# Key-tile load tracking: semaphores rotated per load part, with per-part waits in the transposes

A Trainium2 kernel in raw Bass, reviewed for correctness before it was run.

## The reference

~~~python
import numpy as np
import jax
import jax.numpy as jnp
def _softmax(x, axis=-1):
    return jax.nn.softmax(x, axis=axis)
def _gelu(x):
    return jax.nn.gelu(x, approximate=True)
def _silu(x):
    return jax.nn.silu(x)
def _sigmoid(x):
    return jax.nn.sigmoid(x)
def _layernorm(x, axis=-1, eps=1e-05):
    m = jnp.mean(x, axis=axis, keepdims=True)
    v = jnp.var(x, axis=axis, keepdims=True)
    return (x - m) / jnp.sqrt(v + eps)
def _scatter_add(tgt, idx, src, axis=0):
    return tgt.at[idx].add(src)
def _segment_sum(src, seg, n):
    return jax.ops.segment_sum(src, seg, n)
kernel_name = 'mk_rec_standalone_d1_rec_r8_ef249e'
def setup_inputs(seed: int=0):
    np.random.seed(seed)
    _w = jnp.asarray
    def _rec_inputs():
        import jax
        import jax.numpy as jnp
        _rk = jax.random.key(seed)
        r_q = -9.80646e-05 + 1.00041 * jax.random.normal(jax.random.fold_in(_rk, 1), (2048, 128), jnp.float32)
        r_k = -9.97791e-05 + 0.999858 * jax.random.normal(jax.random.fold_in(_rk, 2), (2048, 200, 128), jnp.float32)
        r_mask = jax.random.randint(jax.random.fold_in(_rk, 3), (2048, 200), 0, 2, jnp.int32)
        return (r_q, r_k, r_mask)
    r_q, r_k, r_mask = _rec_inputs()
    def _L0_rec_setup():
        import jax, jax.numpy as jnp
        import numpy as np
        B, L, D, H = (512, 200, 128, 64)
        NEG = -1000000000.0
        key = jax.random.key(seed)
        ks = jax.random.split(key, 6)
        q = jax.random.normal(ks[0], (B, D), dtype=jnp.float32)
        k = jax.random.normal(ks[1], (B, L, D), dtype=jnp.float32)
        mask = jax.random.randint(ks[2], (B, L), 0, 2, dtype=jnp.int32)
        W1 = jax.random.normal(ks[3], (4 * D, H), dtype=jnp.float32) * (1.0 / np.sqrt(4 * D))
        b1 = jnp.zeros((H,), dtype=jnp.float32)
        alpha = jnp.full((1,), 0.25, dtype=jnp.float32)
        W2 = jax.random.normal(ks[4], (H, 1), dtype=jnp.float32) * (1.0 / np.sqrt(H))
        b2 = jnp.zeros((1,), dtype=jnp.float32)
        return {'q': q, 'k': k, 'mask': mask, 'W1': W1, 'b1': b1, 'alpha': alpha, 'W2': W2, 'b2': b2}
    _L0_rec_all = _L0_rec_setup()
    _L0_rec_in = {k: v for k, v in _L0_rec_all.items() if k in ('W1', 'b1', 'alpha', 'W2', 'b2')}
    del _L0_rec_all
    return {'r_q': r_q, 'r_k': r_k, 'r_mask': r_mask, 'L0_rec_W1': _L0_rec_in['W1'], 'L0_rec_b1': _L0_rec_in['b1'], 'L0_rec_alpha': _L0_rec_in['alpha'], 'L0_rec_W2': _L0_rec_in['W2'], 'L0_rec_b2': _L0_rec_in['b2']}
def reference(r_q, r_k, r_mask, L0_rec_W1, L0_rec_b1, L0_rec_alpha, L0_rec_W2, L0_rec_b2):
    import jax
    import jax.numpy as jnp
    def _L0_rec_ref(q, k, mask, W1, b1, alpha, W2, b2):
        import jax, jax.numpy as jnp
        import numpy as np
        B, L, D, H = (512, 200, 128, 64)
        NEG = -1000000000.0
        qe = jnp.broadcast_to(q[:, None, :], k.shape)
        feat = jnp.concatenate([qe, k, qe - k, qe * k], axis=-1)
        h = feat @ W1 + b1
        h = jnp.where(h >= 0, h, alpha[0] * h)
        a = (h @ W2 + b2)[..., 0]
        a = jnp.where(mask == 0, jnp.float32(NEG), a)
        w = jax.nn.softmax(a, axis=-1)
        return jnp.einsum('bl,bld->bd', w, k)
    y = _L0_rec_ref(r_q, r_k, r_mask, L0_rec_W1, L0_rec_b1, L0_rec_alpha, L0_rec_W2, L0_rec_b2)
    return y
_drawn_inputs = setup_inputs
def setup_inputs(seed=0):
    import zlib
    import numpy as np
    out = dict(_drawn_inputs(seed))
    spreads = {'L0_rec_b1': (0.0, 0.275)}
    factors = {}
    for name, (base, spread) in spreads.items():
        noise = np.random.default_rng([zlib.crc32(name.encode()), seed]).standard_normal(out[name].shape)
        drawn = base * np.exp(spread * noise) if base else spread * noise
        out[name] = jnp.asarray(drawn.astype(out[name].dtype))
    for name, factor in factors.items():
        out[name] = (out[name] * factor).astype(out[name].dtype)
    return out
~~~

## The kernel before

This version failed with a semaphore race:

~~~text
SemaphoreRace: SP (I-71) waits for semaphore $100 keys_in0 >= 16, which can be met by SP (I-66) (incremented it to 16) and also by SP (I-69) (incremented it to 64): on hardware the wait may pass after either.
~~~

~~~python
from contextlib import ExitStack
import concourse.bass as bass
from concourse import mybir
F32 = mybir.dt.float32
I32 = mybir.dt.int32
ALU = mybir.AluOpType
ACT = mybir.ActivationFunctionType
AX_X = mybir.AxisListType.X
P = 128
B, L, D, H = 2048, 200, 128, 64
SUB = 16
KP = P // SUB
J = L // KP
TILES = B // SUB
GT = 4
GROUPS = TILES // GT
SLOTS = 10
LAG = 6
AHEAD = SLOTS - LAG - 1
STEPS = TILES + LAG + 2
QUADS = 4
QP = P // QUADS
HALF_Q = QP // 2
BQ = SUB // QUADS
CD = D // QP
HALVES = 2
PAIRS = 4
TBUF = 3
CUTS = [0, 6, 12, 18, J]
PIECES = len(CUTS) - 1
LOAD_CUTS = [0, 3, 6, 9, 12, 15, 18, 21, J]
PARTS = len(LOAD_CUTS) - 1
WINDOW = 4
HEAD_J = 12
HSETS = 3
NEG = -1000000000.0
def ge(eng, sem, value):
    if value > 0:
        eng.wait_ge(sem, value)
def attention_pooling(nc, r_q, r_k, r_mask, W1, b1, alpha, W2, b2, out):
    k_tiles = r_k.rearrange("(n b) (i j) d -> n (b i) (j d)", b=SUB, i=KP)
    mask_rows = r_mask.rearrange("(g s c w) l -> g c s w l", s=GT, c=QUADS, w=BQ)
    out_rows = out.rearrange("(g s c w) d -> g c s w d", s=GT, c=QUADS, w=BQ)
    q_rows = r_q.rearrange("(t y a w) d -> a y t (w d)", y=QP, a=QUADS, w=BQ)
    w1_rows = W1.rearrange("(f x) h -> x f h", x=QP)
    probs_dram = nc.dram_tensor("probs_scratch", [2, P, L], F32, kind="Internal").ap()
    probs_tiles = probs_dram.rearrange("x (c h s w) (i j) -> x h s c (w i) j", c=QUADS, h=2, s=GT, i=KP)[:, 0]
    with ExitStack() as ctx:
        def sb(name, shape, dt=F32):
            return ctx.enter_context(nc.sbuf_tensor(name, shape, dt))
        def ps(name, shape):
            return ctx.enter_context(nc.psum_tensor(name, shape, F32))
        def sem(name):
            return ctx.enter_context(nc.semaphore(name))
        keys = sb("keys", [P, SLOTS, J * D])
        keysT = sb("keysT", [P, TBUF, J * P])
        weff = sb("weff", [P, 2, BQ, CD, H])
        act = sb("act", [P, HALVES, QUADS, L])
        masks = sb("masks", [P, 2, L], I32)
        logits = sb("logits", [P, L])
        expd = sb("expd", [P, 2, L])
        probs_k = sb("probs_k", [P, 2, GT, J])
        pool_w = sb("pool_w", [P, 2, J, SUB])
        parts = sb("parts", [P, GT, D])
        pooled = sb("pooled", [P, 2, D])
        neg_max = sb("neg_max", [P, 1])
        exp_sum = sb("exp_sum", [P, 2])
        inv_sum = sb("inv_sum", [P, 2])
        own_b = sb("own_b", [P, SUB])
        quad_b = sb("quad_b", [P, SUB])
        place = sb("place", [P, GT, P])
        neg = sb("neg", [P, L])
        nshift = sb("nshift", [P, GROUPS])
        qX = sb("qX", [P, TILES, BQ, CD])
        wq = sb("wq", [P, CD, H])
        wk = sb("wk", [P, CD, H])
        al = sb("al", [P, 1])
        al1 = sb("al1", [P, 1])
        sgn2 = sb("sgn2", [P, 1])
        sgn = sb("sgn", [P, 1])
        wp = sb("wp", [P, CD, H])
        b1s = sb("b1s", [P, 1])
        b1c = sb("b1c", [P, 1])
        b2c = sb("b2c", [P, 1])
        w2c = sb("w2c", [P, 1])
        w2win = sb("w2win", [P, 2 * HALF_Q - 2])
        biast = sb("biast", [P, TILES, HALVES, QUADS])
        hP = ps("hP", [P, 6, 512])
        scoreP = ps("scoreP", [P, 512])
        poolP = ps("poolP", [P, 512])
        keys_in = [sem(f"keys_in{x}") for x in range(SLOTS)]
        mask_in = [sem(f"mask_in{x}") for x in range(2)]
        q_in = sem("q_in")
        w1_in = sem("w1_in")
        params_in = sem("params_in")
        consts_base = sem("consts_base")
        consts_done = sem("consts_done")
        zeroed = sem("zeroed")
        fold = sem("fold")
        qx_done = sem("qx_done")
        bias_mm = sem("bias_mm")
        bias_done = sem("bias_done")
        shift_mm = sem("shift_mm")
        keysT_done = sem("keysT_done")
        weffq_done = sem("weffq_done")
        weff_done = sem("weff_done")
        main_done = sem("main_done")
        t_done = sem("t_done")
        act_done = sem("act_done")
        score_done = sem("score_done")
        logits_ready = sem("logits_ready")
        scores_read = sem("scores_read")
        max_done = sem("max_done")
        exp_done = sem("exp_done")
        inv_done = sem("inv_done")
        probs_out = sem("probs_out")
        probs_in = [sem(f"probs_in{x}") for x in range(2 * GT)]
        poolw_done = sem("poolw_done")
        part_done = sem("part_done")
        parts_done = sem("parts_done")
        pooled_done = sem("pooled_done")
        pooled_moved = sem("pooled_moved")
        out_done = [sem(f"out_done{x}") for x in range(2)]
        w1 = act[:].rearrange("p k a l -> p (k a l)")[:, 0:4 * CD * H].rearrange("p (f c h) -> p f c h", f=4, c=CD)
        bias = keysT[:, 2, 0:TILES * HALVES * QUADS].rearrange("p (n k a) -> p n k a", k=HALVES, a=QUADS)
        q_sb = keys[:, SLOTS - 1, 0:B // P * D]
        block = ctx.enter_context(nc.Block())
        @block.sync
        def _(sp):
            def load_part(n, x):
                n_, x_ = (n, x - WINDOW) if x >= WINDOW else (n - 1, x - WINDOW + PARTS)
                if n_ >= 0:
                    sp.wait_ge(keys_in[n_ % SLOTS], (n_ // SLOTS * PARTS + x_ + 1) * 16)
                at = slice(LOAD_CUTS[x] * D, LOAD_CUTS[x + 1] * D)
                sp.dma_start(keys[:, n % SLOTS, at], k_tiles[n][:, at]).then_inc(keys_in[n % SLOTS], 16)
            def load_keys(n):
                for x in range(PARTS):
                    load_part(n, x)
            def load_mask(g):
                for c in range(QUADS):
                    sp.dma_start(masks[QP * c:QP * c + HALF_Q, g % 2, :],
                                 mask_rows[g, c]).then_inc(mask_in[g % 2], 16)
            sp.dma_start(al[:], alpha.rearrange("(a b) -> a b", b=1).broadcast_to([P, 1])).then_inc(params_in, 16)
            sp.dma_start(b2c[:], b2.rearrange("(a b) -> a b", b=1).broadcast_to([P, 1])).then_inc(params_in, 16)
            for r in range(2):
                sp.dma_start(b1c[H * r:H * r + H, :], b1.rearrange("(a b) -> a b", b=1)).then_inc(params_in, 16)
                sp.dma_start(w2c[H * r:H * r + H, :], W2).then_inc(params_in, 16)
            for a in range(QUADS):
                sp.dma_start(q_sb[QP * a:QP * a + QP, :].rearrange("y (t e) -> y t e", e=BQ * D),
                             q_rows[a]).then_inc(q_in, 16)
            for a in range(QUADS):
                sp.dma_start(w1[QP * a:QP * a + QP].rearrange("x f c h -> x (f c) h"),
                             w1_rows).then_inc(w1_in, 16)
            load_keys(0)
            for n in range(1, SLOTS):
                if n == 3:
                    sp.wait_ge(zeroed, 1)
                    load_mask(0)
                    load_mask(1)
                if n == SLOTS - 1:
                    sp.wait_ge(qx_done, 1)
                load_keys(n)
            for n in range(STEPS):
                for x in range(PARTS):
                    if SLOTS <= n + AHEAD < TILES:
                        if x == 0:
                            sp.wait_ge(part_done, n + AHEAD - SLOTS + 1)
                        load_part(n + AHEAD, x)
                    g = (n - 0) // GT - 1
                    if n % GT == 0 and x == 5 and 0 <= g < GROUPS:
                        sp.wait_ge(exp_done, g + 1)
                        ge(sp, poolw_done, (g - 1) * GT)
                        sp.dma_start(probs_dram[g % 2], expd[:, g % 2, :]).then_inc(probs_out, 16)
                    g = (n - 1) // GT - 1
                    if n % GT == 1 and x == 1 and 0 <= g < GROUPS:
                        sp.wait_ge(probs_out, (g + 1) * 16)
                        for t in range(GT):
                            sp.dma_start(probs_k[:, g % 2, t, :], probs_tiles[g % 2, t]
                                         ).then_inc(probs_in[GT * (g % 2) + t], 16)
                    g = n // GT - 1
                    if n % GT == 1 and x == PARTS // 2 and 0 <= g < GROUPS - 2:
                        sp.wait_ge(scores_read, g + 1)
                        load_mask(g + 2)
                m = n - 1 - LAG
                if m % GT == GT - 1 and 0 <= m < TILES:
                    g = m // GT
                    sp.wait_ge(pooled_moved, g + 1)
                    for c in range(QUADS):
                        sp.dma_start(out_rows[g, c], pooled[QP * c:QP * c + HALF_Q, g % 2, :]
                                     ).then_inc(out_done[g % 2], 16)
            for x in range(2):
                sp.wait_ge(out_done[x], 16 * QUADS * (GROUPS // 2))
        @block.gpsimd
        def _(pool):
            g_ = nc.gpsimd
            def weights(n):
                ge(pool, weff_done, n)
                ge(pool, main_done, PAIRS * (n - 1))
                g_.tensor_tensor(weff[:, n % 2, :, :, :], qX[:, n, :, :].unsqueeze(3).broadcast_to([P, BQ, CD, H]),
                                 wp[:].unsqueeze(1).broadcast_to([P, BQ, CD, H]), ALU.mult
                                 ).then_inc(weffq_done, 1)
                pool.wait_ge(weffq_done, n + 1)
                g_.tensor_tensor(weff[:, n % 2, :, :, :], weff[:, n % 2, :, :, :],
                                 wk[:].unsqueeze(1).broadcast_to([P, BQ, CD, H]), ALU.add
                                 ).then_inc(weff_done, 1)
            g_.memset(own_b[:], 1.0).then_inc(consts_base, 1)
            g_.memset(quad_b[:], 0.0).then_inc(consts_base, 1)
            g_.memset(place[:], 0.0).then_inc(consts_base, 1)
            pool.wait_ge(fold, 7)
            pool.wait_ge(qx_done, 1)
            weights(0)
            pool.wait_ge(consts_base, 3)
            g_.affine_select(out=own_b[:], in_=own_b[:], compare_op=ALU.is_ge, fill=0.0, base=0,
                             pattern=[[-KP, SUB]], channel_multiplier=1).then_inc(consts_base, 1)
            pool.wait_ge(consts_base, 4)
            g_.affine_select(out=own_b[:], in_=own_b[:], compare_op=ALU.is_ge, fill=0.0, base=KP - 1,
                             pattern=[[KP, SUB]], channel_multiplier=-1).then_inc(consts_base, 1)
            for c in range(QUADS):
                pool.wait_ge(consts_base, 5 + c)
                g_.affine_select(out=quad_b[:], in_=quad_b[:], compare_op=ALU.not_equal, fill=1.0,
                                 base=-QP * c, pattern=[[-1, SUB]], channel_multiplier=1
                                 ).then_inc(consts_base, 1)
            pool.wait_ge(consts_base, 5 + QUADS)
            for t in range(GT):
                g_.tensor_copy(place[:, t, :].rearrange("p (c z) -> p c z", c=QUADS)[:, :, BQ * t:BQ * t + BQ],
                               quad_b[:].rearrange("p (c w) -> p c w", c=QUADS)).then_inc(consts_done, 1)
            for n in range(STEPS):
                if n + 1 < TILES:
                    weights(n + 1)
                m = n + 1 - LAG
                if 0 <= m < TILES:
                    g, t = m // GT, m % GT
                    pool.wait_ge(probs_in[GT * (g % 2) + t], (g // 2 + 1) * 16)
                    ge(pool, part_done, m - 1)
                    g_.tensor_tensor(pool_w[:, m % 2, :, :],
                                     probs_k[:, g % 2, t, :].unsqueeze(2).broadcast_to([P, J, SUB]),
                                     own_b[:].unsqueeze(1).broadcast_to([P, J, SUB]), ALU.mult
                                     ).then_inc(poolw_done, 1)
        @block.scalar
        def _(act_e):
            a_ = nc.scalar
            def scale_pair(p):
                if not 0 <= p < PAIRS * TILES:
                    return
                n, k, pair = p // PAIRS, p // 2 % 2, p % 2
                act_e.wait_ge(main_done, p + 1)
                if pair == 0:
                    ge(act_e, score_done, HALVES * (n - 1) + k + 1)
                for a in (2 * pair, 2 * pair + 1):
                    a_.activation(act[:, k, a, :], hP[:, 2 * (p % HSETS) + a % 2, 0:L], ACT.Identity,
                                  bias=biast[:, n, k, a:a + 1], scale=al[:]).then_inc(t_done, 1)
            def fill(g):
                a_.activation(logits[:], neg[:], ACT.Identity, bias=nshift[:, g:g + 1]).then_inc(logits_ready, 1)
            a_.preload_act_table(ACT.Exp)
            act_e.wait_ge(bias_done, QUADS + 1)
            for n in range(STEPS):
                m = n - 1 - LAG
                if 0 <= m < TILES:
                    act_e.wait_ge(part_done, m + 1)
                    ge(act_e, pooled_done, m // GT)
                    a_.activation(parts[:, m % GT, :], poolP[:, 0:D], ACT.Copy).then_inc(parts_done, 1)
                scale_pair(PAIRS * n - 1)
                scale_pair(PAIRS * n)
                if n == 0:
                    act_e.wait_ge(fold, 11)
                    fill(0)
                g = n // GT - 1
                if n % GT == 0 and 0 <= g < GROUPS:
                    act_e.wait_ge(max_done, g + 1)
                    ge(act_e, probs_out, (g - 1) * 16)
                    ge(act_e, inv_done, g - 1)
                    a_.activation(expd[:, g % 2, :], logits[:], ACT.Exp, bias=neg_max[:],
                                  accum_out=exp_sum[:, g % 2:g % 2 + 1]).then_inc(exp_done, 1)
                    if g + 1 < GROUPS:
                        act_e.wait_ge(exp_done, g + 1)
                        fill(g + 1)
                if m % GT == GT - 1 and 0 <= m < TILES:
                    g = m // GT
                    act_e.wait_ge(pooled_done, g + 1)
                    act_e.wait_ge(inv_done, g + 1)
                    ge(act_e, out_done[g % 2], g // 2 * 16 * QUADS)
                    a_.activation(pooled[:, g % 2, :], poolP[:, D:2 * D], ACT.Copy,
                                  scale=inv_sum[:, g % 2:g % 2 + 1]).then_inc(pooled_moved, 1)
                scale_pair(PAIRS * n + 1)
                scale_pair(PAIRS * n + 2)
        @block.vector
        def _(dve):
            v_ = nc.vector
            def transpose_piece(n, piece):
                if n >= TILES:
                    return
                if piece == 0:
                    dve.wait_ge(keys_in[n % SLOTS], (n // SLOTS + 1) * 16 * PARTS)
                    ge(dve, main_done, PAIRS * (n + 1 - TBUF))
                j0, j1 = CUTS[piece:piece + 2]
                v_.transpose(keysT[:, n % TBUF, j0 * D:j1 * D], keys[:, n % SLOTS, j0 * D:j1 * D]).then_inc(keysT_done, 1)
            def activate(p):
                if not 0 <= p < PAIRS * TILES:
                    return
                k, pair = p // 2 % 2, p % 2
                dve.wait_ge(t_done, 2 * p + 2)
                bank = 2 * (p % HSETS)
                v_.tensor_tensor(act[:, k, 2 * pair:2 * pair + 2, :], hP[:, bank:bank + 2, 0:L],
                                 act[:, k, 2 * pair:2 * pair + 2, :], ALU.max).then_inc(act_done, 1)
            def mask_scores(g):
                dve.wait_ge(score_done, HALVES * GT * (g + 1))
                dve.wait_ge(logits_ready, g + 1)
                dve.wait_ge(mask_in[g % 2], (g // 2 + 1) * (16 * QUADS))
                v_.copy_predicated(logits[:].rearrange("p (i j) -> p i j", i=KP),
                                   masks[:, g % 2, :].rearrange("p (i j) -> p i j", i=KP),
                                   scoreP[:, 0:L].rearrange("p (j i) -> p i j", i=KP)
                                   ).then_inc(scores_read, 1)
                dve.wait_ge(scores_read, g + 1)
                ge(dve, exp_done, g)
                v_.tensor_reduce(neg_max[:], logits[:], AX_X, ALU.max, negate=True).then_inc(max_done, 1)
            v_.memset(masks[:].rearrange("p a l -> p (a l)"), 0).then_inc(zeroed, 1)
            v_.memset(scoreP[:], 0.0)
            v_.memset(poolP[:], 0.0)
            v_.memset(w2win[:], 0.0).then_inc(zeroed, 1)
            v_.memset(neg[:], NEG).then_inc(zeroed, 1)
            dve.wait_ge(q_in, 16 * QUADS)
            v_.transpose(qX[:].rearrange("p (t y) w c -> p t (w c) y", y=QP), q_sb).then_inc(qx_done, 1)
            dve.wait_ge(w1_in, 16 * QUADS)
            dve.wait_ge(params_in, 6 * 16)
            v_.tensor_scalar(sgn2[:], al[:], 1.0, 2.0, ALU.is_le, ALU.mult).then_inc(fold, 1)
            v_.tensor_tensor(wq[:], w1[:, 0, :, :], w1[:, 2, :, :], ALU.add).then_inc(fold, 1)
            v_.tensor_tensor(wk[:], w1[:, 1, :, :], w1[:, 2, :, :], ALU.subtract).then_inc(fold, 1)
            dve.wait_ge(fold, 1)
            v_.tensor_scalar(sgn[:], sgn2[:], 1.0, None, ALU.subtract).then_inc(fold, 1)
            dve.wait_ge(fold, 4)
            v_.tensor_scalar(wk[:], wk[:], sgn[:], None, ALU.mult).then_inc(fold, 1)
            v_.tensor_scalar(wp[:], w1[:, 3, :, :], sgn[:], None, ALU.mult).then_inc(fold, 1)
            v_.tensor_scalar(wq[:], wq[:], sgn[:], None, ALU.mult).then_inc(fold, 1)
            v_.tensor_scalar(b1s[:], b1c[:], sgn[:], None, ALU.mult).then_inc(fold, 1)
            v_.tensor_scalar(al1[:], al[:], 1.0, None, ALU.subtract).then_inc(fold, 1)
            dve.wait_ge(zeroed, 2)
            for r in range(2):
                mm = v_.tensor_scalar(w2win[H * r:H * r + H, HALF_Q - 2 + r:HALF_Q - 1 + r], w2c[H * r:H * r + H, :],
                                      sgn[H * r:H * r + H, :], None, ALU.mult)
            mm.then_inc(fold, 1)
            for piece in range(2):
                transpose_piece(0, piece)
            dve.wait_ge(bias_mm, 1)
            dve.wait_ge(fold, 9)
            for a in range(QUADS):
                v_.tensor_scalar(bias[:, :, :, a], hP[:, a, 0:TILES * HALVES].rearrange("p (n k) -> p n k", k=HALVES),
                                 b1s[:], None, ALU.add).then_inc(bias_done, 1)
            dve.wait_ge(bias_done, QUADS)
            v_.tensor_scalar(biast[:], bias[:], al1[:], None, ALU.mult).then_inc(bias_done, 1)
            for piece in range(2, 4):
                transpose_piece(0, piece)
            dve.wait_ge(shift_mm, 1)
            v_.tensor_scalar(nshift[:], scoreP[:, 0:GROUPS], b2c[:], -1.0, ALU.add, ALU.mult).then_inc(fold, 1)
            for piece in range(2):
                transpose_piece(1, piece)
            for n in range(STEPS):
                g = n // GT - 1
                group = n % GT == 0 and 0 <= g < GROUPS
                transpose_piece(n + 1, 2)
                activate(PAIRS * n - 1)
                transpose_piece(n + 1, 3)
                activate(PAIRS * n)
                if group:
                    mask_scores(g)
                transpose_piece(n + 2, 0)
                activate(PAIRS * n + 1)
                if group:
                    dve.wait_ge(exp_done, g + 1)
                    ge(dve, pooled_moved, g - 1)
                    v_.reciprocal(inv_sum[:, g % 2:g % 2 + 1], exp_sum[:, g % 2:g % 2 + 1]).then_inc(inv_done, 1)
                transpose_piece(n + 2, 1)
                activate(PAIRS * n + 2)
        @block.tensor
        def _(pe):
            t_ = nc.tensor
            def pair_block(p, c):
                n, k, pair = p // PAIRS, p // 2 % 2, p % 2
                kT = keysT[:, n % TBUF, :].rearrange("p (j c y) -> p j c y", j=J, c=CD)
                for a in (2 * pair, 2 * pair + 1):
                    for r in range(2):
                        w = 2 * k + r
                        mm = t_.matmul(hP[H * r:H * r + H, 2 * (p % HSETS) + a % 2, 0:L],
                                       weff[QP * a:QP * a + QP, n % 2, w, c, :],
                                       kT[QP * a:QP * a + QP, :, c, KP * w:KP * w + KP],
                                       start=(c == 0), stop=(c == CD - 1))
                return mm
            def first_layer(p):
                begins = p < PAIRS * TILES
                if begins:
                    if p % PAIRS == 0:
                        pe.wait_ge(keysT_done, PIECES * (p // PAIRS + 1))
                        pe.wait_ge(weff_done, p // PAIRS + 1)
                    ge(pe, act_done, p - HSETS + 1)
                for c in range(CD // 2):
                    if p > 0:
                        mm = pair_block(p - 1, c + CD // 2)
                        if c == CD // 2 - 1:
                            mm.then_inc(main_done, 1)
                    if begins:
                        pair_block(p, c)
            def second_layer(n, k):
                pe.wait_ge(act_done, PAIRS * n + 2 * k + 2)
                if n == 0 and k == 0:
                    pe.wait_ge(fold, 11)
                if n % GT == 0 and k == 0:
                    ge(pe, scores_read, n // GT)
                t = HALVES * (n % GT) + k
                for a in range(QUADS):
                    mm = t_.matmul(scoreP[QP * a:QP * a + HALF_Q, 0:L],
                                   w2win[:, HALF_Q - 2 - 2 * t:2 * HALF_Q - 2 - 2 * t],
                                   act[:, k, a, :], start=(t == 0), stop=(t == HALVES * GT - 1))
                mm.then_inc(score_done, 1)
            def pool_keys(m, j0, j1):
                if j0 == 0:
                    pe.wait_ge(poolw_done, m + 1)
                    ge(pe, parts_done, m)
                    ge(pe, pooled_moved, m // GT)
                for j in range(j0, j1):
                    c = j % QUADS
                    mm = t_.matmul(poolP[QP * c:QP * c + SUB, 0:D], pool_w[:, m % 2, j, :],
                                   keys[:, m % SLOTS, j * D:(j + 1) * D], start=(j < QUADS), stop=(j + QUADS >= J))
                if j1 == J:
                    mm.then_inc(part_done, 1)
            def add_parts(g):
                pe.wait_ge(consts_done, GT)
                pe.wait_ge(parts_done, GT * (g + 1))
                for t in range(GT):
                    mm = t_.matmul(poolP[:, D:2 * D], place[:, t, :], parts[:, t, :], start=(t == 0),
                                   stop=(t == GT - 1))
                mm.then_inc(pooled_done, 1)
            pe.wait_ge(fold, 7)
            pe.wait_ge(qx_done, 1)
            q_cols = qX[:].rearrange("p n (k r) c -> p r c n k", r=2)
            for c in range(CD):
                for a in range(QUADS):
                    for r in range(2):
                        mm = t_.matmul(hP[H * r:H * r + H, a, 0:TILES * HALVES], wq[QP * a:QP * a + QP, c, :],
                                       q_cols[QP * a:QP * a + QP, r, c], start=(c == 0), stop=(c == CD - 1))
            mm.then_inc(bias_mm, 1)
            pe.wait_ge(fold, 10)
            pe.wait_ge(bias_done, QUADS)
            by_group = bias[:].rearrange("p (g s) k a -> p s k a g", s=GT)
            for s in range(GT):
                for k in range(HALVES):
                    t = HALVES * s + k
                    for a in range(QUADS):
                        mm = t_.matmul(scoreP[QP * a:QP * a + HALF_Q, 0:GROUPS],
                                       w2win[:, HALF_Q - 2 - 2 * t:2 * HALF_Q - 2 - 2 * t], by_group[:, s, k, a, :],
                                       start=(t == 0), stop=(t == HALVES * GT - 1))
            mm.then_inc(shift_mm, 1)
            for n in range(STEPS):
                m = n - LAG
                late = n > LAG and m % GT == 0
                if n < TILES:
                    first_layer(PAIRS * n)
                    first_layer(PAIRS * n + 1)
                if n == TILES:
                    first_layer(PAIRS * n)
                if late and m <= TILES:
                    add_parts(m // GT - 1)
                if 0 <= m < TILES and not late:
                    pool_keys(m, 0, HEAD_J)
                if 0 <= n - 1 < TILES:
                    second_layer(n - 1, 1)
                if n < TILES:
                    first_layer(PAIRS * n + 2)
                    first_layer(PAIRS * n + 3)
                if 0 <= m < TILES:
                    pool_keys(m, 0 if late else HEAD_J, J)
                if n < TILES:
                    second_layer(n, 0)
_INS = ["r_q", "r_k", "r_mask", "L0_rec_W1", "L0_rec_b1", "L0_rec_alpha", "L0_rec_W2", "L0_rec_b2"]
def kernel(**inputs):
    import numpy as np
    import concourse.bacc as bacc
    from concourse.bass_utils import run_bass_kernel_spmd
    nc = bacc.Bacc("TRN2", target_bir_lowering=False, num_devices=1)
    arrays, args = {}, []
    for name in _INS:
        a = np.ascontiguousarray(inputs[name])
        arrays[f"in_{name}"] = a
        args.append(nc.dram_tensor(f"in_{name}", a.shape, mybir.dt.from_np(a.dtype), kind="ExternalInput").ap())
    args.append(nc.dram_tensor("out_rows", (B, D), F32, kind="ExternalOutput").ap())
    attention_pooling(nc, *args)
    r = run_bass_kernel_spmd(nc, [arrays], core_ids=[0])
    return r.results[0]["out_rows"]
~~~

## The change

Each key tile is loaded in eight parts, with four loads in flight at a time. Completion is now counted on four semaphores that rotate by global part number `i = n * PARTS + x`, instead of one semaphore per slot. A load waits until the previous load on its own semaphore has finished, which also enforces the window. Each transpose piece on VectorE waits only for the parts it reads, so transposing can begin before the whole tile has arrived.

~~~diff
--- before.py
+++ after.py
@@ -87,9 +87,9 @@
         biast = sb("biast", [P, TILES, HALVES, QUADS])
         hP = ps("hP", [P, 6, 512])
         scoreP = ps("scoreP", [P, 512])
         poolP = ps("poolP", [P, 512])
-        keys_in = [sem(f"keys_in{x}") for x in range(SLOTS)]
+        keys_in = [sem(f"keys_in{x}") for x in range(WINDOW)]
         mask_in = [sem(f"mask_in{x}") for x in range(2)]
         q_in = sem("q_in")
         w1_in = sem("w1_in")
         params_in = sem("params_in")
@@ -127,13 +127,12 @@
         block = ctx.enter_context(nc.Block())
         @block.sync
         def _(sp):
             def load_part(n, x):
-                n_, x_ = (n, x - WINDOW) if x >= WINDOW else (n - 1, x - WINDOW + PARTS)
-                if n_ >= 0:
-                    sp.wait_ge(keys_in[n_ % SLOTS], (n_ // SLOTS * PARTS + x_ + 1) * 16)
+                i = n * PARTS + x
+                ge(sp, keys_in[i % WINDOW], i // WINDOW * 16)
                 at = slice(LOAD_CUTS[x] * D, LOAD_CUTS[x + 1] * D)
-                sp.dma_start(keys[:, n % SLOTS, at], k_tiles[n][:, at]).then_inc(keys_in[n % SLOTS], 16)
+                sp.dma_start(keys[:, n % SLOTS, at], k_tiles[n][:, at]).then_inc(keys_in[i % WINDOW], 16)
             def load_keys(n):
                 for x in range(PARTS):
                     load_part(n, x)
             def load_mask(g):
@@ -288,10 +287,13 @@
             v_ = nc.vector
             def transpose_piece(n, piece):
                 if n >= TILES:
                     return
+                for x in range(PARTS):
+                    if CUTS[piece] <= LOAD_CUTS[x] < CUTS[piece + 1]:
+                        i = n * PARTS + x
+                        dve.wait_ge(keys_in[i % WINDOW], (i // WINDOW + 1) * 16)
                 if piece == 0:
-                    dve.wait_ge(keys_in[n % SLOTS], (n // SLOTS + 1) * 16 * PARTS)
                     ge(dve, main_done, PAIRS * (n + 1 - TBUF))
                 j0, j1 = CUTS[piece:piece + 2]
                 v_.transpose(keysT[:, n % TBUF, j0 * D:j1 * D], keys[:, n % SLOTS, j0 * D:j1 * D]).then_inc(keysT_done, 1)
             def activate(p):
~~~

## The check

The check is the build for the chip, then a run in the instruction-level simulator with its race detector on. The run must end, and the outputs must be finite and agree with the reference within bounds. The ways it can end:

A. it passes
B. a data race: two accesses to the same memory (SBUF, PSUM or DRAM) that nothing orders, a PSUM bank conflict among them
C. a semaphore race: a wait that different increments can meet, or an increment or clear that is not ordered with a wait and can change what the wait sees
D. deadlock or hang: instructions wait on each other for ever, whether the build finds the cycle, the simulator stops, or the run times out
E. NaN or inf turns up in an output or on the way
F. wrong values: finite, but they differ from the reference by more than the check allows
G. a read of memory that was never written or still holds another tile's data, or an access out of bounds
H. the build refuses the kernel: no space, an operand or instruction that the hardware rules do not allow, or a check of the builder such as low-precision accumulation
I. the chip stops the program with an error

## The review, before the run

**Order on `keys_in`.** Part `i` increments `keys_in[i % 4]` by 16. Before it is issued, SP runs `ge(sp, keys_in[i % WINDOW], i // WINDOW * 16)`.
- Part 4 waits for semaphore 0 at 16, which only part 0 can produce. Part 8 waits for 32, which needs parts 0 and 4.
- No semaphore ever has two loads outstanding. The Trainium skill's page "DMA: Bandwidth & Descriptors" asks for this, because two in-flight DMAs that share a semaphore can fill each other's count.
- The old report named parts 0 and 3 unordered on `keys_in0`. They now use semaphores 0 and 3.

**Consumer counts.** VectorE waits for `(i // WINDOW + 1) * 16`.
- With `CUTS` 0, 6, 12, 18, 25 and `LOAD_CUTS` 0, 3, 6, …, 21, 25, piece 0 takes parts 0 and 1, piece 1 takes 2 and 3, piece 2 takes 4 and 5, and piece 3 takes 6 and 7. Every column a piece reads is covered.
- The last part, 1023, waits for 256 × 16 = 4096, which is also that semaphore's final total.

**Other readers of `keys`.** `pool_keys` on TensorE has no `keys_in` wait. `first_layer` waits `keysT_done >= PIECES * (n + 1)`, and all four pieces together have waited for all eight parts. Pooling trails by `LAG` = 6, so it is covered.

**Slot reuse.** Tile n+3 overwrites the slot of tile n-7 after `part_done >= n - 6`. That covers TensorE's reads, and VectorE's reads through `keysT_done`. `q_sb` sits in slot 9, and SP waits for `qx_done` before loading it.

**Deadlock.** SP keeps its four-deep window, and VectorE's waits are weaker than before.
- VectorE trip n needs parts of tiles n+1 and n+2, issued in SP trips n-2 and n-1.
- SP's stops on `exp_done`, `probs_out`, `scores_read` and `pooled_moved` each depend on work no later than the same trip. At n = 4g+10, `add_parts(g)`, the `pooled` copy and the output DMA line up. The last group lands at n = 134, and `STEPS` is 136.

**Other DMA semaphores.**
- `params_in` waits for 96 from six loads. `q_in` and `w1_in` wait for 64 from four.
- `mask_in` is reloaded only after `scores_read`.
- `probs_in` is reused two groups later, behind `poolw_done >= (g - 1) * GT`, which also protects `probs_dram` and `probs_k`.
- `out_done` is waited on before `pooled` is rewritten.

**`keysT`, `weff`, `act`, `hP`.**
- Tile n reuses `keysT` after `main_done >= 4(n-2)`, and `weff` after 4(n-1).
- `hP` rotates three bank pairs behind `act_done >= p - 2`. ScalarE finishes with both banks (`t_done`) before VectorE reads them.
- `act` is rewritten after `score_done`.
- `bias` lies in `keysT` buffer 2; its TensorE reads finish before `shift_mm`, which VectorE awaits before tile 2 is transposed.
- `w1` lies in `act`, which ScalarE first writes after `bias_done` reaches 5.

**PSUM groups.** A starting matmul clears the bits of its bank and quadrants ("PSUM — Partial Sum Buffer" in the Trainium skill). In `poolP`, `add_parts` runs between complete `pool_keys` groups, guarded by `parts_done` and `pooled_moved`. `scoreP` restarts after `scores_read`.

**Layout and numerics.** Key columns follow l = 25i + j, and `mask_scores` undoes the (j, i) order. `w2win` puts tile s, half k, row r at 4s + 2k + r, matching `mask_rows`. Taking out `bias` before the max and subtracting the score shift only from the masked fill leaves the softmax unchanged. Idle score rows are zeroed and stay finite. All data but the int32 `masks` is fp32.

**Space.** The SBUF tensors take about 210.6 kB per partition, under 208 KiB, and their sizes are unchanged. Six fewer semaphores are needed.

**Least trusted place.** The four-semaphore rotation deserves the least trust. VectorE may wait for 16 while SP has moved that semaphore to 48. The count only rises, and each increment is ordered after the one before it, so only one increment can first meet a wait. A second risk is that the old failure came early and may have hidden a later fault; tracing the remaining buffers found none.

Chances: A 83%, B 4%, C 5%, D 2%, E 1%, F 2%, G 1%, H 1%, I 1%.

Forecast: A

## The result

The version passed the check. It also gave the right result on a Trainium2 chip.

## Why

**What the earlier failure decides.** Before the change, all eight parts of a tile incremented the semaphore of the tile's slot, and four loads could be in flight. The tool named a wait of SP for `keys_in0 >= 16` that could be met by the increment to 16 "and also by SP (I-69) (incremented it to 64)". In the old code, 16 is what `load_part(0, 4)` asks for. It meant that part 0 had landed, but the count could not say which of parts 0 to 3 had supplied it.

**Why the rotation is sound.** Part `i` now increments `keys_in[i % WINDOW]`, and SP first runs `ge(sp, keys_in[i % WINDOW], i // WINDOW * 16)`.
- Parts 0 to 3 ask for 0 and go to four different semaphores. Part 4 waits for semaphore 0 at 16, where only part 0 has been issued. Part 8 waits for 32, and part 4 was issued only after part 0 had finished.
- At most one load is therefore outstanding on each semaphore, and each multiple of 16 belongs to one load. The same wait keeps the window at four.

**Why VectorE reads only landed data.** Each piece runs `dve.wait_ge(keys_in[i % WINDOW], (i // WINDOW + 1) * 16)` for the parts that start inside it.
- Pieces 0 to 3 take parts 0–1, 2–3, 4–5 and 6–7, whose columns are exactly those of the pieces.
- SP may already have moved the semaphore further. That does no harm, because every later increment on it comes after the one being waited for.

**Why TensorE needs no wait of its own.** `pool_keys` reads `keys` directly. It runs after `pe.wait_ge(keysT_done, PIECES * (p // PAIRS + 1))` for the same tile, and the four pieces together waited for all eight parts. The old code had the whole-tile wait at piece 0; now the cover comes from the sum of the pieces.

**Why a slot is not overwritten early.** In trip n, SP runs `sp.wait_ge(part_done, n + AHEAD - SLOTS + 1)`, which is n-6, before it loads tile n+3 over tile n-7. TensorE has then finished with tile n-7, and its `keysT_done` wait puts VectorE's transposes before that. The q rows in slot 9 are protected by `sp.wait_ge(qx_done, 1)`.

**Slips that would have broken it (not run).**
- Without the `+ 1` in VectorE's wait, a piece would ask only for the load four parts earlier and could read bytes still in flight.
- Without SP's `ge`, loads `i` and `i + 4` could be outstanding on one semaphore, and the old ambiguity would return.
- Waiting on the semaphore of a piece's first part alone, instead of one per part, would leave the other part of the piece unordered.

**What is not settled.** The passes show the whole kernel to be right together. They do not test each wait alone, so no run shows which of the older waits are needed. No timing is given, so whether the earlier start of the transposes saves time is open.

## On a chip

A simulator pass leaves open how the loads' completions interleave on hardware; by the Trainium skill's page "DMA: Bandwidth & Descriptors", a load's increment of 16 arrives in pieces from engines that finish independently, and two loads in flight on one semaphore were seen on trn2 to let stale data through. Here the chip gave the right result as well, and the code keeps at most one key load outstanding per `keys_in` semaphore, so the result does not rest on lucky timing of those counts.

## The review in hindsight

The forecast was right. The deciding step was "No semaphore ever has two loads outstanding", worked out with parts 4 and 8 and tied to the ambiguity in the old report.

The second necessary step was to find the reader that the change left without a wait of its own: "`pool_keys` on TensorE has no `keys_in` wait", closed through `keysT_done`. The doubt that VectorE might wait for 16 while the count stands at 48 was also answered correctly: the increments on one semaphore are ordered, so a higher count still includes the earlier load.

One small gap is real. The review computes a final total of 4096 and does not ask whether a semaphore can hold it. By count, the old per-slot totals ended at no more than 13 × 8 × 16 = 1664, so the change raises the largest value on these semaphores. The passed runs answer that for this size.

## What to carry to other kernels

When several DMAs are in flight and a wait must tell one of them from the others, give each in-flight position its own semaphore, and wait for the previous load on that semaphore before issuing the next. Each multiple of 16 then belongs to one load. When a whole-buffer wait is split into per-part waits, list every reader of the buffer and check that the parts' waits together still cover the readers that have none of their own.
